# A change to a kernel

A Trainium2 kernel in raw Bass. Each change is traced through the code before it is run; then its result is given, and at the end why.

## The inputs

From the reference program:

~~~python
kernel_name = 'mk_metaformer_d1_conv_nchw384_r2_16ce35'
~~~

The reference program's inputs, by name, type and shape:

~~~text
x: float32 [16, 192, 32, 32]
L0_conv_temperature: float32 [8, 1, 1]
L0_conv_qkv_w: float32 [576, 192]
L0_conv_qkv_b: float32 [576]
L0_conv_proj_w: float32 [192, 192]
L0_conv_proj_b: float32 [192]
L0_ffn_gate_w: float32 [192, 4]
L0_ffn_gate_b: float32 [4]
L0_ffn_w1: float32 [4, 192, 768]
L0_ffn_b1: float32 [4, 768]
L0_ffn_w2: float32 [4, 768, 192]
L0_ffn_b2: float32 [4, 192]
~~~

## The kernel

This version passes the check below. Parts that the changes do not touch are left out, as marked.

~~~python
from contextlib import ExitStack
import concourse.bass as bass
from concourse import mybir
F32 = mybir.dt.float32
F16 = mybir.dt.float16
I32 = mybir.dt.int32
ALU = mybir.AluOpType
ACT = mybir.ActivationFunctionType
AX = mybir.AxisListType
B, C, NTOK = 16, 192, 1024
NH, HD = 8, 24
P = 128
HC = C // 2
NT = NTOK // P
HALF = 512
QKV = 3 * C
QCOLS = QKV // 2
NE, HID = 4, 4 * C
WJ = (QKV + C) // HC
PROJ = QKV + NE
WCOLS = PROJ + C + NE
WSCALE = 64.0
OSCALE = 16.0
# ... lines 24 to 30 stand in the diff
ID, GATE, MEAN, RSTD, ROW = C, C + 1, C + 3, C + 4, C + 8
PACK1, PACK2 = 5 * HID // 2, NK * C
BIAS1 = PACK1 + PACK2
BIAS2 = BIAS1 + NK
PACK = BIAS2 + C
WPIECES = 5
WUNIT = 12
EXP_RANGE = 60.0
KROWS = 4 * HD
REP_Q, REP_K = 16 * 4, 16 * 6
SROWS = KROWS + 2
GH = NH // 2
UNITS = NH * NT
PVS = 2 * UNITS // GH
PHASE = UNITS // 4
PV_UNITS = [GH * p + at for p in range(UNITS // GH) for at in ((6, 7) if p % (PHASE // GH) == 0 else (5, 7))]
TAKE_AT = 3
BANKS = 3
PRING = 8
QRING = 2
QKRING = 4
LN1_EPS, LN2_EPS, NORM_EPS = 1e-6, 1e-5, 1e-12
MAGIC = 1597463007.0
PRODUCTS = [(0, 0, P), (1, 1, P), (2, 2, P), (0, 3, P), (1, 4, P)]
class Steps:
    def __init__(self, eng, sem, base=0):
        self.eng, self.sem, self.base, self.n = eng, sem, base, 0
    def mark(self, ins):
        ins.then_inc(self.sem, 1)
        self.n += 1
        return self.n
    def wait(self, n):
        self.eng.wait_ge(self.sem, self.base + n)
    def now(self, ins):
        self.wait(self.mark(ins))
def rsqrt(eng, steps, v, y, t, part):
    if part == 0:
        rsqrt_guess(eng, steps, v, y, t)
    steps.now(eng.scalar_tensor_tensor(t, y, -0.5, y, ALU.mult, ALU.mult))
    steps.now(eng.tensor_tensor(t, t, v, ALU.mult))
    steps.now(eng.scalar_tensor_tensor(y, t, 1.5, y, ALU.add, ALU.mult))
def rsqrt_guess(eng, steps, v, y, t):
    steps.now(eng.tensor_scalar(t.bitcast(I32), v.bitcast(I32), 1, None, ALU.logical_shift_right))
    steps.now(eng.tensor_scalar(y.bitcast(I32), t.bitcast(I32), -1.0, MAGIC, ALU.mult, ALU.add))
def mean_and_var(eng, steps, stats, mean, var, t, eps, done=None):
    steps.mark(eng.tensor_tensor(mean, stats[:, :, 1], stats[:, :, 4], ALU.add))
    steps.mark(eng.tensor_tensor(t, stats[:, :, 1], stats[:, :, 4], ALU.subtract))
    steps.now(eng.tensor_tensor(var, stats[:, :, 2], stats[:, :, 5], ALU.add))
    steps.mark(eng.tensor_scalar(mean, mean, 0.5, 0.0, ALU.mult, ALU.add))
    steps.mark(eng.tensor_scalar(t, t, 0.5, 0.0, ALU.mult, ALU.add))
    steps.now(eng.tensor_scalar(var, var, 1.0 / C, eps, ALU.mult, ALU.add))
    steps.now(eng.tensor_tensor(t, t, t, ALU.mult))
    last = eng.tensor_tensor(var, var, t, ALU.add)
    if done is None:
        steps.now(last)
    else:
        last.then_inc(done, 1)
class Mlp:
    def __init__(self, nc, ctx):
        def sb(name, shape, dt=F32):
            return ctx.enter_context(nc.sbuf_tensor(name, shape, dt))
        self.ident = sb("ident", [P, P])
        self.ident16 = sb("ident16", [P, P], F16)
        self.table = sb("table", [P, 3, NTILE], I32)
        self.s_bl = ctx.enter_context(nc.semaphore("m_b_load"))
        self.s_load = ctx.enter_context(nc.semaphore("m_w_load"))
        self.s_split = ctx.enter_context(nc.semaphore("m_w_split"))
        self.s_pack = ctx.enter_context(nc.semaphore("m_w_pack"))
        self.rows = nc.dram_tensor("sorted_rows", [NPAIR * CAP, ROW], F32, kind="Internal").ap()
        self.pack = nc.dram_tensor("expert_pack", [NE, P, PACK], F32, kind="Internal").ap()
        self.y_tokens = nc.dram_tensor("y_tokens", [B * NTOK + TROWS, C], F32, kind="Internal").ap()
    def stage(self, nc, ctx):
        def sb(name, shape, dt=F32):
            return ctx.enter_context(nc.sbuf_tensor(name, shape, dt))
        even = sb("even", [P, 2 * NH * NTOK], F16)
        self.w1_flat = even[:, 0:NE * 5 * HID]
        self.w1 = self.w1_flat.rearrange("p (e s n) -> p e s n", e=NE, s=5)
        self.stacks_even = even[0:SROWS, :].rearrange("p (a h n) -> p a h n", a=2, h=NH)
        heads = sb("heads", [P, NE * 2 * NK * C], F16)
        self.w2_flat = heads[:, :]
        self.w2 = self.w2_flat.rearrange("p (e s k c) -> p e s k c", e=NE, s=2, k=NK)
# ... lines 112 to 145 left out
    def load_expert(self, sp, e, w1, w2):
        for s, (lo, hi, at) in enumerate(((0, P, 0), (P, C, 0), (64, C, 0))):
            sp.dma_start(self.stage1[at:at + hi - lo, s, :], w1[e, lo:hi, :]).then_inc(self.s_load, 16)
        sp.dma_start(self.stage1[64:P, 1, :], w1[e, 0:64, :]).then_inc(self.s_load, 16)
        sp.dma_start(self.stage2[:, :, :], w2[e].rearrange("(k p) c -> p k c", p=P)).then_inc(self.s_load, 16)
    def split_piece(self, dve, e, i):
        w1, w2, a, b = self.w1, self.w2, self.stage1, self.stage2
        if i == 0:
            dve.wait_ge(self.s_load, 80 * (e + 1))
        if i < 2:
            dst, src = ((w1[:, e, 0:3, :], a[:, :, :]), (w2[:, e, 0, :, :], b[:, :, :]))[i]
# ... lines 157 to 160 left out
        if i == 3:
            dve.memset(w1[64:P, e, 4, :], 0.0)
        src, hi, lo = ((a[:, 0, :], w1[:, e, 0, :], w1[:, e, 3, :]),
                       (a[0:64, 1, :], w1[0:64, e, 1, :], w1[0:64, e, 4, :]),
                       (b[:, :, :], w2[:, e, 0, :, :], w2[:, e, 1, :, :]))[i - 2]
# ... lines 166 to 235 left out
def attention_phase(nc, ctx, mlp, mlp_args, x, temp, qkv_w, qkv_b, proj_w, proj_b, x1_tokens):
    def sb(name, shape, dt=F32):
        return ctx.enter_context(nc.sbuf_tensor(name, shape, dt))
    def sem(name):
        return ctx.enter_context(nc.semaphore(name))
    x_img = x.rearrange("b (k c) h w -> b c k (h w)", k=2)
    mlp.stage(nc, ctx)
# ... lines 243 to 263 left out
    xn_t = sb("xn_t", [P, 2, 3, P], F16)
# ... lines 265 to 277 left out
    rows = sb("rows", [P, NT, ROW])
    rows_x1, rows_mean, rows_rstd, rows_id = rows[:, :, 0:C], rows[:, :, MEAN], rows[:, :, RSTD], rows[:, :, ID]
# ... lines 280 to 309 left out
    index = sb("index", [P, NT], I32)
    scatter_ok = sb("scatter_ok", [P, 1])
    iota_i = sb("iota_i", [P, NT], I32)
    iota_t = sb("iota_t", [P, NTILE])
# ... lines 314 to 316 left out
    ntile_i = sb("ntile_i", [P, NPAIR], I32)
# ... lines 318 to 322 left out
    tile_d, tile_in, tile_v = (flat[:, i * NTOK:i * NTOK + NTILE * NPAIR].rearrange("p (i c) -> p i c", c=NPAIR) for i in range(3))
    tile_row, tile_a, tile_b = (flat[:, (3 + i) * NTOK:(3 + i) * NTOK + NTILE] for i in range(3))
# ... lines 325 to 327 left out
    ps_s = ctx.enter_context(nc.psum_tensor("ps_s", [P, 2, 2, HALF], F32))
    ps_o = ctx.enter_context(nc.psum_tensor("ps_o", [P, HALF], F32))
    ps_m = ctx.enter_context(nc.psum_tensor("ps_m", [P, BANKS, HALF], F32))
# ... lines 331 to 347 left out
    with nc.Block() as block:
        @block.sync
        def _(sp):
            wv = qkv_w.rearrange("(j r) c -> r j c", r=HC)
            wp = proj_w.rearrange("(j r) c -> r j c", r=HC)
            sp.dma_start(temps[:, :], temp.rearrange("h a b -> (a b) h").to_broadcast([P, NH])).then_inc(s_temps, 16)
            for lo in (0, C):
                sp.dma_start(w_src[:, 0:6, lo:lo + C], wv).then_inc(s_wload, 16)
                sp.dma_start(w_src[:, 6:WJ, lo:lo + C], wp).then_inc(s_wload, 16)
# ... lines 357 to 365 left out
            for c in range(NPAIR):
                sp.dma_start(mlp.rows[c * CAP:c * CAP + TROWS, :].rearrange("(p s) w -> p s w", s=SLOT),
                             rows[:, 0:SLOT, :]).then_inc(s_filled, 16)
        @block.scalar
        def _(act):
            gate_w, gate_b, w1, b1, w2, b2 = mlp_args
# ... lines 372 to 379 left out
        def _(pool):
# ... lines 381 to 394 left out
            fill.mark(pool.memset(rows[:, :, :], 0.0))
            fill.now(pool.iota(iota_i[:, 0:SLOT], pattern=[[1, SLOT]], base=B * NTOK, channel_multiplier=SLOT))
            fill.now(pool.tensor_copy(rows[:, 0:SLOT, ID], iota_i[:, 0:SLOT]))
# ... lines 398 to 409 left out
            own.now(pool.iota(iota_t[:, :], pattern=[[1, NTILE]], base=0, channel_multiplier=0,
# ... lines 411 to 413 left out
            for i in range(2):
                spare = B * NTOK + i * P
                pool.dma_start(mlp.y_tokens[spare:spare + P, :], rows[:, 0, 0:C]).then_inc(s_scatter[i], 8 * NT)
        @block.tensor
        def _(pe):
# ... lines 419 to 421 left out
            for s, lo in ((0, 0), (1, P), (2, 64)):
                for j in range(0, WJ, 4):
                    if n >= 2:
                        pe.wait_ge(s_wt_free, n - 1)
                    for i in range(4):
                        mm = pe.transpose(ps_m[:, n % 2, i * HC:(i + 1) * HC], w_src[:, j + i, lo:lo + P], ident[0:HC, 0:HC])
                    mm.then_inc(s_wt, 1)
# ... lines 429 to 431 left out
            for k in range(2):
                mm = pe.matmul(ps_s[:, 0, 0, 0:NE], ones[0:HC, :], mlp.half_g[:, k, :], start=(k == 0), stop=(k == 1))
            mm.then_inc(s_wg, 1)
            pe.wait_ge(s_wgc, 1)
            for s, lo in ((0, 0), (1, P), (2, 64)):
                for k in range(2):
                    mm = pe.matmul(ps_s[:, (s + 1) // 2, (s + 1) % 2, 0:NE], w_src[:, WJ - 2 + k, lo:lo + P],
                                   mlp.half_g[:, k, :], start=(k == 0), stop=(k == 1))
                mm.then_inc(s_wg, 1)
            for k in range(2):
                mm = pe.matmul(ps_o[:, 0:NE], ones[0:HC, :], bias_gx[:, k, :], start=(k == 0), stop=(k == 1))
            mm.then_inc(s_wg, 1)
        @block.vector
        def _(dve):
# ... lines 446 to 461 left out
            for s in range(3):
                for j in range(0, WJ, 4):
                    dve.wait_ge(s_wt, n + 1)
                    lo, hi = j * HC, (j + 4) * HC
                    if hi <= QKV:
                        mm = dve.tensor_scalar(w_f32[:, s, lo:hi], ps_m[:, n % 2, 0:hi - lo], WSCALE, None, ALU.mult)
                    else:
                        dve.tensor_scalar(w_f32[:, s, lo:QKV], ps_m[:, n % 2, 0:QKV - lo], WSCALE, None, ALU.mult)
                        mm = dve.tensor_scalar(w_f32[:, s, PROJ:PROJ + C], ps_m[:, n % 2, QKV - lo:hi - lo], WSCALE, None,
                                               ALU.mult)
                    mm.then_inc(s_wt_free, 1)
# ... lines 473 to 540 left out
    def place_heads(sp, nxt, pair):
        r, cols = pair % 2, slice(2 * pair * P, 2 * (pair + 1) * P)
        half = NH // 2
        for j in range(2):
            for at in (0, 2 * HD):
                sp.dma_start(stacks[nxt][at:at + 2 * HD, 0, j:NH:2, cols],
                             heads_t[2 * HD * j:2 * HD * (j + 1), r, 0:half, :]).then_inc(s_rep_q[r], 16)
        for j in range(2):
            for at, lo, n in ((0, 0, 2 * HD), (2 * HD, HD, HD), (3 * HD, 0, HD)):
                lo += 2 * HD * j
                sp.dma_start(stacks[nxt][at:at + n, 1, j:NH:2, cols],
                             heads_t[lo:lo + n, r, half:NH, :]).then_inc(s_rep_k[r], 16)
    def sp_image(sp, img, par):
        if not isinstance(img, int) or img + 2 < B:
            sp.wait_ge(s_job, jobs_before(img) + jobs_of(img).index(("x", NT - 1)) + 1)
            nxt = img + 2 if isinstance(img, int) else (img + 2) % B
            sp.dma_start(x_in[:, :, :], x_img[nxt]).then_inc(s_x, 16)
# ... lines 558 to 573 left out
    def scores(pe, img, par, u):
# ... lines 575 to 587 left out
        for i in range(2):
            m = 2 * pair + i
            mm = pe.matmul(ps_s[:, u % 2, i, :], stacks[par][:, 1, h, m * P:(m + 1) * P],
                           stacks[par][:, 0, h, f * HALF:(f + 1) * HALF], start=True, stop=True)
        mm.then_inc(s_scores, 1)
    def pv(pe, img, par, k):
# ... lines 594 to 599 left out
        for j in range(GH):
            mm = pe.matmul(ps_o[32 * j:32 * j + 32, :], v_aug[:, par, m, g * GH + j, :],
                           probs[:, (GH * p + j) % PRING, i * HALF:(i + 1) * HALF], start=(m == 0), stop=(m == NT - 1))
        mm.then_inc(s_pv, 1)
    def products(pe, out, rows_t, cols):
        for i, (c, w, rows) in enumerate(PRODUCTS):
            mm = pe.matmul(out, rows_t[0:rows, c, :], w_all[0:rows, w, cols], start=(i == 0), stop=(i == 4))
        return mm
    def pe_job(pe, img, par, n, job):
        kind, t = job
        bank = job_bank(img, par, n)
# ... lines 611 to 619 left out
        if kind == "x":
            if t == 0:
                pe.wait_ge(s_x, 16 * (img + 2))
            for k in range(2):
                mm = pe.transpose(bank[:, k * HC:(k + 1) * HC], x_in[:, k, tile], ident[0:HC, 0:HC])
        elif kind == "n":
            pe.wait_ge(s_xn, npre + t + 1)
            b16 = bank.bitcast(F16)
            for k in range(3):
                mm = pe.transpose(b16[:, k * P:(k + 1) * P], xn_split[:, t % 2, k * P:(k + 1) * P], ident16[:, :])
        elif kind in "uv":
# ... lines 631 to 634 left out
            mm = products(pe, bank[:, 0:end - off], xn_t[:, t % 2, :, :], slice(off, end))
        elif kind == "q":
            pe.wait_ge(s_qk, npre + t + 1)
            b16 = bank.bitcast(F16)
            for h in range(NH):
                mm = pe.transpose(b16[0:KROWS, h * P:(h + 1) * P],
                                  qk_split[:, t % QRING, 2 * h:2 * h + 2, :].rearrange("p h n -> p (h n)"), ident16[:, :])
        elif kind == "a":
            if t == 0:
                pe.wait_ge(s_o, 4 * img)
            for g in range(2):
                mm = pe.transpose(bank[:, g * P:(g + 1) * P], o_sb[:, 1 - par, g, tile], ident[:, :])
        elif kind == "b":
            pe.wait_ge(s_o_lo, NT * (img - 1) + t + 1)
            b16 = bank.bitcast(F16)
            for k in range(3):
                mm = pe.transpose(b16[:, k * P:(k + 1) * P], o_split[:, t % 2, k * P:(k + 1) * P], ident16[:, :])
        elif kind == "r":
            pe.wait_ge(s_count, routes(img)[-1 if t else 0][1])
            pe.matmul(bank[:, 0:NPAIR], before16[:, :], counts[:, 0:NPAIR], start=True, stop=False)
            mm = pe.matmul(bank[:, 0:NPAIR], ones16[:, :], counts[:, NPAIR:2 * NPAIR], start=False, stop=True)
        elif kind == "z":
            pe.wait_ge(s_carry, B + 1)
            mm = pe.matmul(bank[:, 0:NPAIR], ones16[:, :], counts[:, NPAIR:2 * NPAIR], start=True, stop=True)
        else:
            wait_taken(pe, img, ("b", t))
            mm = products(pe, bank[:, 0:C + NE], o_t[:, t % 2, :, :], slice(PROJ, WCOLS))
        mm.then_inc(s_job, 1)
    def pe_image(pe, img, par, attend=True):
# ... lines 664 to 674 left out
    def act_image(act, img, par, attend=True):
        n = 0
        for u in range(UNITS):
# ... lines 678 to 687 left out
            for kind, t in jobs_at(img, u):
# ... lines 689 to 691 left out
                if scalar and kind in "nb":
                    act.activation((xn_t if kind == "n" else o_t)[:, t % 2, :, :].rearrange("p k n -> p (k n)"),
# ... lines 694 to 706 left out
    def dve_job(dve, img, par, n, job, pre, post, route):
        kind, t = job
        done = jobs_before(img, False) + count(img, jobs_of(img)[:n], False)
        bank = job_bank(img, par, n)
# ... lines 711 to 713 left out
        nxt = 1 - par
# ... lines 715 to 724 left out
        elif kind == "v":
            dve.tensor_scalar(gx[:, t, :], bank[:, QCOLS:QCOLS + NE], 1.0 / WSCALE, None, ALU.mult)
            dve.scalar_tensor_tensor(v_aug[:, nxt, t, :, 0:HD], bank[:, HC:HC + C].rearrange("p (h d) -> p h d", d=HD),
# ... lines 728 to 761 left out
        else:
# ... lines 763 to 767 left out
            dve.scalar_tensor_tensor(dots[:, t, :], bank[:, C:C + NE], scale, gx_res[:, nxt, t, :], ALU.mult, ALU.add)
            dve.scalar_tensor_tensor(rows_x1[:, t, :], bank[:, 0:C], scale, x_res[:, nxt, t, :],
# ... lines 770 to 818 left out
    def row_pairs(dve, number, route):
# ... lines 820 to 823 left out
        route.mark(dve.tensor_tensor(rows[:, :, GATE:GATE + 2], pick[:, :, :], gates[:, :, 0:4:3], ALU.add))
        dve.tensor_scalar(rows_id, rows_id, 1.0 * NTOK, None, ALU.add).then_inc(s_rows, 1)
    def tile_table(dve, bank, route):
        by_tile = lambda v: v.unsqueeze(1).to_broadcast([P, NTILE, NPAIR])
        number = iota_t[:, :].unsqueeze(2).to_broadcast([P, NTILE, NPAIR])
        dve.tensor_copy(held[:, :], bank[:, 0:NPAIR]).then_inc(s_job_done, 1)
        dve.wait_ge(s_job_done, jobs_before(B, False) + count(B, jobs_of(B), False))
        route.mark(dve.tensor_scalar(last_row[:, :], held[:, :], -1.0 * TROWS, None, ALU.add))
        route.now(dve.tensor_scalar(ntile[:, :], held[:, :], TROWS - 1.0, None, ALU.add))
        route.now(dve.tensor_copy(ntile_i[:, :], ntile[:, :]))
        route.now(dve.tensor_scalar(ntile_i[:, :], ntile_i[:, :], TROWS.bit_length() - 1, None, ALU.logical_shift_right))
# ... lines 835 to 840 left out
        route.now(dve.scalar_tensor_tensor(tile_d, tile_d, 1.0 * TROWS, by_tile(last_row[:, :]), ALU.mult, ALU.min))
# ... lines 842 to 889 left out
    def pool_image(pool, img, par):
        for u in range(UNITS):
            for at, number in routes(img):
# ... lines 893 to 899 left out
                if u in at["put"]:
                    t = at["put"].index(u)
                    pool.indirect_dma_start(mlp.rows[:, :], bass.IndirectOffsetOnAxis(ap=index[:, t:t + 1], axis=0),
                                            rows[:, t, :], None).then_inc(s_scatter[2 * t // NT], 16)
# ... lines 904 to 922 left out
    def dve_image(dve, img, par, attend=True):
# ... lines 924 to 940 left out
            if isinstance(img, int) and img == B - 1 and WUNIT <= u and (u % WUNIT) < WPIECES and u // WUNIT <= NE:
                if u == WUNIT:
                    dve.wait_ge(s_probs, UNITS * (B - 1))
                    dve.wait_ge(s_sumsq, NT * B)
                    dve.wait_ge(s_qk, NT * B)
                    for r in range(2):
                        dve.wait_ge(s_rep_q[r], 2 * REP_Q * B)
                        dve.wait_ge(s_rep_k[r], 2 * REP_K * B)
                    dve.wait_ge(s_job, jobs_before(B - 1))
                mlp.split_piece(dve, u // WUNIT - 1, u % WUNIT)
            for at, number in routes(img):
                for stage, step in (("stats", row_stats), ("logits", row_logits), ("ranks", row_ranks), ("gates", row_gates),
                                    ("classes", row_classes), ("pairs", row_pairs)):
                    if u == at[stage]:
                        step(dve, number, route)
            if has_pre(img):
                if u == GX_AT:
                    wait_taken(dve, img, ("c" if has_post(img) else "v", NT - 1))
                    pre.now(dve.tensor_tensor(std[:, :], var[:, :], rstd[:, :], ALU.mult))
                    pre.now(dve.tensor_tensor(gx[:, :, :], gx[:, :, :], std[:, :].unsqueeze(2).to_broadcast([P, NT, NE]),
                                              ALU.mult))
                    pre.now(dve.tensor_tensor(gx_res[:, 1 - par, :, :], gx[:, :, :],
                                              const_gx[:, :].unsqueeze(1).to_broadcast([P, NT, NE]), ALU.add))
                if u == X_UNITS[-1] + 1:
                    wait_taken(dve, img, ("x", NT - 1))
                    mean_and_var(dve, pre, stats, mean[:, :], var[:, :], tmp8[:, :], LN1_EPS, s_var)
                if u == ROUNDS[0] - 3:
                    for t in range(2):
                        split_rows(dve, img, t, pre)
                r = sum(first <= u for first in ROUNDS) - 1
                v = u - ROUNDS[r]
                if v == 1 and 0 <= r < NT:
                    head_norms(dve, img, r, pre)
                if v in (0, 2, 3) and 0 < r <= NT:
                    split_heads(dve, img, r - 1, pre, (0, 2, 3).index(v))
                if v == 3 and 0 <= r and r + 2 < NT:
                    split_rows(dve, img, r + 2, pre)
        if has_post(img):
            assert post.n == POST_STEPS, post.n
        table = TABLE_STEPS if isinstance(img, int) and img == B else 0
        assert route.n == ROUTE_STEPS * len(routes(img)) + table, route.n
        if has_pre(img):
            assert pre.n == PRE_STEPS, (pre.n, PRE_STEPS)
    with nc.Block() as block:
        @block.sync
        def _(sp):
            sp_image(sp, -1, 1)
            sp_image(sp, 0, 0)
            for img in range(1, B):
                sp_image(sp, img, img % 2)
            sp_image(sp, B, 0)
            sp.wait_ge(mlp.s_pack, 16 * (NE * (NK + 1) + 2 * NE))
        @block.tensor
        def _(pe):
            pe_image(pe, -1, 1, attend=False)
            pe_image(pe, 0, 0)
            for img in range(1, B):
                pe_image(pe, img, img % 2)
            pe_image(pe, B, 0, attend=False)
        @block.scalar
        def _(act):
            act_image(act, -1, 1, attend=False)
            act_image(act, 0, 0)
            for img in range(1, B):
                act_image(act, img, img % 2)
            act_image(act, B, 0, attend=False)
        @block.gpsimd
        def _(pool):
            pool_image(pool, -1, 1)
            pool_image(pool, 0, 0)
            for img in range(1, B):
                pool_image(pool, img, img % 2)
            pool_image(pool, B, 0)
            for half in s_scatter:
                pool.wait_ge(half, 8 * NT * (B + 1))
        @block.vector
        def _(dve):
            dve_image(dve, -1, 1, attend=False)
            dve_image(dve, 0, 0)
            for img in range(1, B):
# ... lines 1021 to 1030 stand in the diff
    with ExitStack() as inner:
        expert_stage(nc, inner, mlp)
    with ExitStack() as inner:
        output_stage(nc, inner, mlp, out)
def expert_stage(nc, ctx, mlp):
    def sb(name, shape, dt=F32):
        return ctx.enter_context(nc.sbuf_tensor(name, shape, dt))
    def sem(name):
        return ctx.enter_context(nc.semaphore(name))
    ident16 = mlp.ident16
    packs = sb("packs", [P, 2, 2, PACK])
    rows = sb("tile_rows", [P, 2, SLOT, ROW])
    xn = sb("m_xn", [P, SLOT, C])
    xn_split = sb("m_xn_split", [P, SLOT, 2 * C], F16)
    xn_t = sb("m_xn_t", [P, 2, 3, TROWS], F16)
# ... lines 1046 to 1056 stand in the diff
    s_xn = sem("m_xn")
    s_job = sem("m_job")
    s_job_done = sem("m_job_done")
    s_w1 = sem("m_h")
    s_gelu = sem("m_gelu")
    s_h = sem("m_hsplit")
    s_w2 = sem("m_y")
    s_acc0 = sem("m_acc0")
    s_acc = sem("m_acc")
    s_pre = sem("m_pre")
    s_own = sem("m_own")
    s_zero = sem("m_zero")
    s_token = sem("m_token")
    s_put = sem("m_put")
    def w1(par, slot, w, k):
        plane = packs[:, par, slot, 0:PACK1].bitcast(F16).rearrange("p (s n) -> p s n", s=5)
        return plane[:, w, k * P:(k + 1) * P]
    def w2(par, slot, w, k):
        return packs[:, par, slot, PACK1:BIAS1].bitcast(F16).rearrange("p (s k c) -> p s k c", s=2, k=NK)[:, w, k, :]
    def bias1(par, slot, k):
        return packs[:, par, slot, BIAS1 + k:BIAS1 + k + 1]
    def bias2(par, slot):
        return packs[:, par, slot, BIAS2:PACK]
    def has_next(tile):
        return not isinstance(tile, int) or tile + 1 < NTILE
    def has_last(tile):
        return not isinstance(tile, int) or tile >= 1
    def loaded(tile):
        return 16 * (tile // 2 + 1)
    def load_rows(sp, i):
        first = sp.value_load(mlp.table[0:1, 0, i:i + 1], min_val=0, max_val=NPAIR * CAP - TROWS)
        sp.dma_start(rows[:, i % 2, :, :],
                     mlp.rows[bass.ds(first, TROWS), :].rearrange("(p s) w -> p s w", s=SLOT)).then_inc(s_row[i % 2], 16)
    def load_pack(sp, i, slot):
        e = sp.value_load(mlp.table[0:1, 1 + slot, i:i + 1], min_val=0, max_val=NE - 1)
        sp.dma_start(packs[:, i % 2, slot, :],
                     mlp.pack[bass.ds(e, 1), :, :].rearrange("a p w -> (a p) w")).then_inc(s_pack[i % 2][slot], 16)
    def first_product(pe, tile, par, n):
        slot, k = n // NK, n % NK
        if n == 0:
            pe.wait_ge(s_job_done, SLOT * (tile + 1))
        if k == 0:
            pe.wait_ge(s_pack[par][slot], loaded(tile))
# ... lines 1100 to 1106 stand in the diff
        slot, k = n // NK, n % NK
        pe.wait_ge(s_h, STEPS * tile + n + 1)
        if k == 0 and not (isinstance(tile, int) and tile == 0):
            pe.wait_ge(s_acc, 2 * tile - 1 + slot)
        for t in range(SLOT):
# ... lines 1112 to 1118 stand in the diff
    def transposes(pe, tile, t):
        if t == 0:
            pe.wait_ge(s_xn, tile + 2)
        if not (isinstance(tile, int) and tile == -1 and t == 0):
            pe.wait_ge(s_job_done, SLOT * (tile + 1) + t)
        b16 = ps_j[:, :].bitcast(F16)
        for k in range(3):
            mm = pe.transpose(b16[:, k * P:(k + 1) * P], xn_split[:, t, k * P:(k + 1) * P], ident16[:, :])
        mm.then_inc(s_job, 1)
    def pe_tile(pe, tile, par, main=True):
        for n in range(STEPS):
            if main:
                first_product(pe, tile, par, n)
            if n >= LAG and main:
                second_product(pe, tile, par, n - LAG)
            elif n < LAG and has_last(tile):
                second_product(pe, tile - 1, 1 - par, STEPS - LAG + n)
            if has_next(tile) and N_AT <= n < N_AT + SLOT:
                transposes(pe, tile, n - N_AT)
    def act_tile(act, tile, par):
        for n in range(STEPS):
            slot, k = n // NK, n % NK
# ... lines 1141 to 1158 stand in the diff
            if has_last(tile) and n == SCATTER_ROWS_AT:
                wait_rows(pool, tile - 1)
            if main:
# ... lines 1162 to 1168 stand in the diff
    def add_expert(dve, tile, par, slot, own):
        dve.wait_ge(s_w2, STEPS * tile + (slot + 1) * NK)
        if slot and not (isinstance(tile, int) and tile == 0):
            dve.wait_ge(s_put, 16 * SLOT * tile)
        for t in range(SLOT):
            ins = dve.scalar_tensor_tensor((y_sb if slot else acc)[:, par, t, :],
                                           ps_y[:, slot, t // 2, (t % 2) * C:(t % 2 + 1) * C],
                                           gate_w[:, par, t, slot:slot + 1], acc[:, par, t, :], ALU.mult, ALU.add)
            if t < SLOT - 1:
                own.mark(ins)
        ins.then_inc(s_acc, 1)
        dve.wait_ge(s_acc, 2 * tile + slot + 1)
    def start_acc(dve, tile, nxt, pre):
        for slot in range(2):
            dve.wait_ge(s_pack[nxt][slot], loaded(tile + 1))
        for slot in range(2):
            for t in range(SLOT):
                ins = dve.scalar_tensor_tensor(acc[:, nxt, t, :], bias2(nxt, slot), rows[:, nxt, t, GATE + slot:GATE + slot + 1],
                                               acc[:, nxt, t, :] if slot else rows[:, nxt, t, 0:C], ALU.mult, ALU.add)
                if slot == 0 or t < SLOT - 1:
                    pre.mark(ins)
            if slot == 0:
                pre.wait(pre.n)
        ins.then_inc(s_acc0, 1)
        dve.wait_ge(s_acc0, tile + 2)
    def dve_tile(dve, tile, par, main=True):
        nxt = 1 - par
        pre = Steps(dve, s_pre, TILE_PRE_STEPS * (tile + 1))
        own = Steps(dve, s_own, 0)
        for n in range(STEPS):
            if n == ADD_AT[1] and has_last(tile):
                add_expert(dve, tile - 1, nxt, 1, own)
            if n == ADD_AT[0] and main:
                add_expert(dve, tile, par, 0, own)
            if not has_next(tile):
                continue
            if n == XN_AT:
                dve.wait_ge(s_row[nxt], loaded(tile + 1))
                if not (isinstance(tile, int) and tile == -1):
                    dve.wait_ge(s_xn, tile + 1)
                for t in range(SLOT):
                    pre.mark(dve.tensor_scalar(xn[:, t, :], rows[:, nxt, t, 0:C], rows[:, nxt, t, MEAN:MEAN + 1],
                                               rows[:, nxt, t, RSTD:RSTD + 1], ALU.subtract, ALU.mult))
                pre.wait(pre.n)
            if n == CAST_AT:
                pre.now(dve.tensor_copy(xn_split[:, :, 0:C], xn[:, :, :]))
            if n == SUB_AT:
                dve.tensor_tensor(xn_split[:, :, C:2 * C], xn[:, :, :], xn_split[:, :, 0:C],
                                  ALU.subtract).then_inc(s_xn, 1)
                pre.now(dve.tensor_scalar(gate_w[:, nxt, :, :], rows[:, nxt, :, GATE:GATE + 2], 1.0 / WSCALE, None, ALU.mult))
            if N_AT <= n < N_AT + SLOT:
                t = n - N_AT
                dve.wait_ge(s_job, SLOT * (tile + 1) + t + 1)
                dve.tensor_copy(xn_t[:, nxt, :, t * P:(t + 1) * P],
                                ps_j[:, :].bitcast(F16)[:, 0:3 * P].rearrange("p (k n) -> p k n", k=3)).then_inc(s_job_done, 1)
# ... lines 1224 to 1232 stand in the diff
    with nc.Block() as block:
        @block.sync
        def _(sp):
            for i in range(2):
                load_rows(sp, i)
                for slot in range(2):
                    load_pack(sp, i, slot)
            for i in range(NTILE - 2):
                sp.wait_ge(s_acc0, i + 1)
                sp.wait_ge(s_token, i + 1)
                load_rows(sp, i + 2)
                for slot in range(2):
                    sp.wait_ge(s_w2, STEPS * i + NK * (slot + 1))
                    load_pack(sp, i + 2, slot)
# ... lines 1247 to 1289 stand in the diff
        return ctx.enter_context(nc.sbuf_tensor(name, shape, dt))
    def sem(name):
        return ctx.enter_context(nc.semaphore(name))
    y_img = mlp.y_tokens[0:B * NTOK, :].rearrange("(b p t) c -> b p t c", p=P, t=NT)
    out_img = out.rearrange("b (k c) h w -> b c k (h w)", k=2)
    y_in = sb("y_in", [P, OUT_BUFS, NT, C])
    y_out = sb("y_out", [HC, 2, 2, NTOK])
    ps_t = ctx.enter_context(nc.psum_tensor("ps_t", [P, OUT_BANKS, 512], F32))
    s_in = [sem(f"o_in{i}") for i in range(OUT_BUFS)]
    s_t = sem("o_t_ready")
    s_dve, s_act = sem("o_dve"), sem("o_act")
    s_out = [sem("o_out0"), sem("o_out1")]
    GROUPS = NT // 2
    def load(sp, b):
        sp.dma_start(y_in[:, b % OUT_BUFS, :, :], y_img[b]).then_inc(s_in[b % OUT_BUFS], 16)
    def evict(eng, copy, b, q, done):
        eng.wait_ge(s_t, GROUPS * b + q + 1)
        if b >= 2 and q < 2:
            eng.wait_ge(s_out[b % 2], 16 * (b // 2))
        n = GROUPS * b + q
        copy(y_out[:, b % 2, :, q * 2 * P:(q + 1) * 2 * P],
             ps_t[0:HC, n % OUT_BANKS, :].rearrange("p (k n) -> p k n", k=2)).then_inc(done, 1)
    with nc.Block() as block:
        @block.sync
        def _(sp):
            for b in range(OUT_BUFS):
                load(sp, b)
            for b in range(B):
                sp.wait_ge(s_dve, 2 * (b + 1))
                sp.wait_ge(s_act, 2 * (b + 1))
                sp.dma_start(out_img[b], y_out[:, b % 2, :, :]).then_inc(s_out[b % 2], 16)
                if b + OUT_BUFS < B:
                    sp.wait_ge(s_t, GROUPS * (b + 1))
                    load(sp, b + OUT_BUFS)
            for s in s_out:
                sp.wait_ge(s, 16 * (B // 2))
        @block.tensor
        def _(pe):
            for b in range(B):
                pe.wait_ge(s_in[b % OUT_BUFS], 16 * (b // OUT_BUFS + 1))
                for q in range(GROUPS):
                    n = GROUPS * b + q
                    if n >= OUT_BANKS:
                        pe.wait_ge((s_dve, s_act)[q % 2], (n - OUT_BANKS) // 2 + 1)
                    for s in range(2):
                        for k in range(2):
                            mm = pe.transpose(ps_t[0:HC, n % OUT_BANKS, k * 2 * P + s * P:k * 2 * P + (s + 1) * P],
                                              y_in[:, b % OUT_BUFS, 2 * q + s, k * HC:(k + 1) * HC], mlp.ident[:, :])
                    mm.then_inc(s_t, 1)
        @block.vector
        def _(dve):
            for b in range(B):
                for q in range(0, GROUPS, 2):
                    evict(dve, dve.tensor_copy, b, q, s_dve)
        @block.scalar
        def _(act):
            for b in range(B):
                for q in range(1, GROUPS, 2):
                    evict(act, lambda o, i: act.activation(o, i, ACT.Copy), b, q, s_act)
_INS = ['x', 'L0_conv_temperature', 'L0_conv_qkv_w', 'L0_conv_qkv_b', 'L0_conv_proj_w', 'L0_conv_proj_b',
        'L0_ffn_gate_w', 'L0_ffn_gate_b', 'L0_ffn_w1', 'L0_ffn_b1', 'L0_ffn_w2', 'L0_ffn_b2']
_OUTS = [((B, C, 32, 32), 'float32')]
def metaformer_block(nc, x, temp, qkv_w, qkv_b, proj_w, proj_b, gate_w, gate_b, w1, b1, w2, b2, out, x1_tokens=None):
    if x1_tokens is None:
        x1_tokens = nc.dram_tensor("x1_tokens", [B * NTOK, C], F32, kind="Internal").ap()
    mlp_args = (gate_w, gate_b, w1, b1, w2, b2)
    with ExitStack() as both:
        mlp = Mlp(nc, both)
        with ExitStack() as ctx:
            attention_phase(nc, ctx, mlp, mlp_args, x, temp, qkv_w, qkv_b, proj_w, proj_b, x1_tokens)
        with ExitStack() as ctx:
            mlp_phase(nc, ctx, mlp, x1_tokens, out)
def kernel(**inputs):
    import numpy as _np
    import concourse.bacc as _bacc
    from concourse.bass_utils import run_bass_kernel_spmd as _run
    nc = _bacc.Bacc("TRN2", target_bir_lowering=False, num_devices=1)
    arrays, args = {}, []
    for name in _INS:
        a = _np.ascontiguousarray(inputs[name])
# ... lines 1370 to 1377 left out
~~~

## The check

Each version is built for the chip and then run in the instruction-level simulator with its race detector on. The run must end, and the outputs must be finite and agree with the reference within bounds. A version can fail by a data race, a semaphore race, a deadlock, NaN or inf, wrong values, a read of memory that it has not written, or a refusal by the build. The simulator fills memory that was never written with NaN and refuses most reads of bytes that still belong to an earlier tile.

## Change 1, to the kernel above

~~~diff
--- before.py
+++ after.py
@@ -24,7 +24,7 @@
 NK = HID // P
 PAIRS = [(a, b) for a in range(NE) for b in range(a + 1, NE)]
 NPAIR = len(PAIRS)
-SLOT = 4
+SLOT = 2
 TROWS = SLOT * P
 CAP = B * NTOK
 NTILE = (B * NTOK + NPAIR * (TROWS - 1)) // TROWS
@@ -1021,10 +1021,10 @@
                 dve_image(dve, img, img % 2)
             dve_image(dve, B, 0, attend=False)
 STEPS = 2 * NK
-LAG = 2
-HBUF, HSPLIT = 3, 4
-XN_AT, CAST_AT, SUB_AT, N_AT = 3, 4, 5, 6
-ACC_AT, ADD_AT, SCATTER_ROWS_AT = 9, (8, 2), 4
+LAG = 4
+HBUF, HSPLIT, TBUF = 5, 8, 3
+XN_AT, CAST_AT, SUB_AT, N_AT = 2, 3, 5, 7
+ACC_AT, ADD_AT, SCATTER_ROWS_AT = 9, (10, 4), 6
 TILE_PRE_STEPS = 3 * SLOT + 1
 OUT_BUFS, OUT_BANKS = 4, 8
 def mlp_phase(nc, ctx, mlp, x1_tokens, out):
@@ -1046,11 +1046,11 @@
     h_f32 = sb("h_f32", [P, HBUF, TROWS])
     h_split = sb("h_split", [P, HSPLIT, 2, TROWS], F16)
     gate_w = sb("gate_w", [P, 2, SLOT, 2])
-    token = sb("token", [P, 2, SLOT], I32)
+    token = sb("token", [P, TBUF, SLOT], I32)
     acc = sb("acc", [P, 2, SLOT, C])
     y_sb = sb("y_sb", [P, 2, SLOT, C])
-    ps_h = ctx.enter_context(nc.psum_tensor("ps_h", [P, HBUF, TROWS], F32))
-    ps_y = ctx.enter_context(nc.psum_tensor("ps_y", [P, 2, 2, 512], F32))
+    ps_h = ctx.enter_context(nc.psum_tensor("ps_h", [P, HBUF, 512], F32))
+    ps_y = ctx.enter_context(nc.psum_tensor("ps_y", [P, 2, SLOT // 2, 512], F32))
     ps_j = ctx.enter_context(nc.psum_tensor("ps_j", [P, 512], F32))
     s_row = [sem("m_row_even"), sem("m_row_odd")]
     s_pack = [[sem("m_low_even"), sem("m_high_even")], [sem("m_low_odd"), sem("m_high_odd")]]
@@ -1100,7 +1100,7 @@
         if not (isinstance(tile, int) and STEPS * tile + n < HBUF):
             pe.wait_ge(s_gelu, STEPS * tile + n - HBUF + 1)
         for i, (c, w, rows_k) in enumerate(PRODUCTS):
-            mm = pe.matmul(ps_h[:, n % HBUF, :], w1(par, slot, w, k), xn_t[0:rows_k, par, c, :],
+            mm = pe.matmul(ps_h[:, (STEPS * tile + n) % HBUF, 0:TROWS], w1(par, slot, w, k), xn_t[0:rows_k, par, c, :],
                            start=(i == 0), stop=(i == 4))
         mm.then_inc(s_w1, 1)
     def second_product(pe, tile, par, n):
@@ -1112,7 +1112,7 @@
             y = ps_y[:, slot, t // 2, (t % 2) * C:(t % 2 + 1) * C]
             tok = slice(t * P, (t + 1) * P)
             for i, (hp, wp) in enumerate(((0, 0), (0, 1), (1, 0))):
-                mm = pe.matmul(y, h_split[:, n % HSPLIT, hp, tok], w2(par, slot, wp, k),
+                mm = pe.matmul(y, h_split[:, (STEPS * tile + n) % HSPLIT, hp, tok], w2(par, slot, wp, k),
                                start=(k == 0 and i == 0 and t % 2 == 0), stop=(k == NK - 1 and i == 2),
                                skip_group_check=True)
         mm.then_inc(s_w2, 1)
@@ -1141,18 +1141,18 @@
             act.wait_ge(s_w1, STEPS * tile + n + 1)
             if not (isinstance(tile, int) and STEPS * tile + n < HSPLIT):
                 act.wait_ge(s_w2, STEPS * tile + n - HSPLIT + 1)
-            act.activation(h_split[:, n % HSPLIT, 0, :], ps_h[:, n % HBUF, :], ACT.Gelu, bias=bias1(par, slot, k),
+            act.activation(h_split[:, (STEPS * tile + n) % HSPLIT, 0, :], ps_h[:, (STEPS * tile + n) % HBUF, 0:TROWS], ACT.Gelu, bias=bias1(par, slot, k),
                            scale=1.0 / WSCALE)
             if not (isinstance(tile, int) and STEPS * tile + n < HBUF):
                 act.wait_ge(s_h, STEPS * tile + n - HBUF + 1)
-            act.activation(h_f32[:, n % HBUF, :], ps_h[:, n % HBUF, :], ACT.Gelu, bias=bias1(par, slot, k),
+            act.activation(h_f32[:, (STEPS * tile + n) % HBUF, :], ps_h[:, (STEPS * tile + n) % HBUF, 0:TROWS], ACT.Gelu, bias=bias1(par, slot, k),
                            scale=1.0 / WSCALE).then_inc(s_gelu, 1)
     def wait_rows(pool, tile):
         pool.wait_ge(s_acc, 2 * (tile + 1))
         pool.wait_ge(s_token, tile + 1)
         pool.wait_ge(s_put, 16 * SLOT * (tile + 1))
     def put_rows(pool, tile, par, t):
-        pool.indirect_dma_start(mlp.y_tokens[:, :], bass.IndirectOffsetOnAxis(ap=token[:, par, t:t + 1], axis=0),
+        pool.indirect_dma_start(mlp.y_tokens[:, :], bass.IndirectOffsetOnAxis(ap=token[:, tile % TBUF, t:t + 1], axis=0),
                                 y_sb[:, par, t, :], None).then_inc(s_put, 16)
     def pool_tile(pool, tile, par, main=True):
         for n in range(STEPS):
@@ -1162,7 +1162,7 @@
                 pool.wait_ge(s_gelu, STEPS * tile + n + 1)
                 if not (isinstance(tile, int) and STEPS * tile + n < HSPLIT):
                     pool.wait_ge(s_w2, STEPS * tile + n - HSPLIT + 1)
-                pool.tensor_tensor(h_split[:, n % HSPLIT, 1, :], h_f32[:, n % HBUF, :], h_split[:, n % HSPLIT, 0, :],
+                pool.tensor_tensor(h_split[:, (STEPS * tile + n) % HSPLIT, 1, :], h_f32[:, (STEPS * tile + n) % HBUF, :], h_split[:, (STEPS * tile + n) % HSPLIT, 0, :],
                                    ALU.subtract).then_inc(s_h, 1)
             if has_last(tile) and SCATTER_ROWS_AT <= n < SCATTER_ROWS_AT + SLOT:
                 put_rows(pool, tile - 1, 1 - par, n - SCATTER_ROWS_AT)
@@ -1224,9 +1224,9 @@
             if n == ACC_AT:
                 start_acc(dve, tile, nxt, pre)
             if n == ACC_AT + 1:
-                if not (isinstance(tile, int) and tile < 1):
-                    dve.wait_ge(s_put, 16 * SLOT * (tile + 1))
-                dve.tensor_copy(token[:, nxt, :], rows[:, nxt, :, ID]).then_inc(s_token, 1)
+                if tile + 1 >= TBUF:
+                    dve.wait_ge(s_put, 16 * SLOT * (tile + 3 - TBUF))
+                dve.tensor_copy(token[:, (tile + 1) % TBUF, :], rows[:, nxt, :, ID]).then_inc(s_token, 1)
                 dve.wait_ge(s_token, tile + 2)
         if has_next(tile):
             assert pre.n == TILE_PRE_STEPS, pre.n
@@ -1247,43 +1247,27 @@
         @block.tensor
         def _(pe):
             pe_tile(pe, -1, 1, main=False)
-            pe_tile(pe, 0, 0)
-            with pe.Fori(0, NTILE // 2 - 1) as i:
-                for k in range(2):
-                    pe_tile(pe, i * 2 + 1 + k, 1 - k)
-            pe_tile(pe, NTILE - 2, 1)
-            pe_tile(pe, NTILE - 1, 0)
+            for tile in range(NTILE):
+                pe_tile(pe, tile, tile % 2)
             pe_tile(pe, NTILE, 1, main=False)
         @block.scalar
         def _(act):
-            act_tile(act, 0, 0)
-            with act.Fori(0, NTILE // 2 - 1) as i:
-                for k in range(2):
-                    act_tile(act, i * 2 + 1 + k, 1 - k)
-            act_tile(act, NTILE - 2, 1)
-            act_tile(act, NTILE - 1, 0)
+            for tile in range(NTILE):
+                act_tile(act, tile, tile % 2)
         @block.gpsimd
         def _(pool):
             pool.memset(y_sb[:, 1, 0, :], 0.0).then_inc(s_zero, 1)
             pool.wait_ge(s_zero, 1)
             pool.dma_start(mlp.y_tokens[B * NTOK:B * NTOK + P, :], y_sb[:, 1, 0, :]).then_inc(s_put, 16 * SLOT)
-            pool_tile(pool, 0, 0)
-            with pool.Fori(0, NTILE // 2 - 1) as i:
-                for k in range(2):
-                    pool_tile(pool, i * 2 + 1 + k, 1 - k)
-            pool_tile(pool, NTILE - 2, 1)
-            pool_tile(pool, NTILE - 1, 0)
+            for tile in range(NTILE):
+                pool_tile(pool, tile, tile % 2)
             pool_tile(pool, NTILE, 1, main=False)
             pool.wait_ge(s_put, 16 * SLOT * (NTILE + 1))
         @block.vector
         def _(dve):
             dve_tile(dve, -1, 1, main=False)
-            dve_tile(dve, 0, 0)
-            with dve.Fori(0, NTILE // 2 - 1) as i:
-                for k in range(2):
-                    dve_tile(dve, i * 2 + 1 + k, 1 - k)
-            dve_tile(dve, NTILE - 2, 1)
-            dve_tile(dve, NTILE - 1, 0)
+            for tile in range(NTILE):
+                dve_tile(dve, tile, tile % 2)
             dve_tile(dve, NTILE, 1, main=False)
 def output_stage(nc, ctx, mlp, out):
     def sb(name, shape, dt=F32):
~~~

### Trace

1. Diff, hunk by hunk.
   - `SLOT` goes 4 to 2, so `TROWS` is 256 and `NTILE` = (16384 + 6·255)//256 = 17914//256 = 69 (it was 37).
   - `LAG` 4, `HBUF` 5, `HSPLIT` 8 and `TBUF` 3, with new step positions: xn 2, cast 3, sub 5, transposes 7–8, adds 10 and 4, scatter 6–7.
   - `token` gets `TBUF` slots; `ps_h` is [P,5,512], `ps_y` [P,2,1,512].
   - `ps_h`, `h_f32` and `h_split` are indexed by `STEPS * tile + n`; `token` by tile % 3 with a new `s_put` wait.
   - The `Fori` loops of four engines become Python loops over 69 tiles.

2. Derived sizes. `TILE_PRE_STEPS` = 7. The marks on `pre` are 2 (xn), 1 (cast), 1 (gate) and 2·2−1 = 3 (start_acc), total 7, so the assert holds. The shift `TROWS.bit_length() - 1` is 8, right for 256. `tile_d` takes 69·6 = 414 columns, below its `NTOK` stride of 1024.

3. Fill rows and spare tokens. Identifiers run from 16384 over 128·2 values, up to 16639. `y_tokens` has 16384 + 256 rows, so all are in bounds. The two spare stores cover `spare` = 16384 and 16512, 128 rows each, ending exactly at the tensor's end. The fill DMA writes 256 rows per pair, as much as one tile reads. The clamp of a class shorter than a tile, and the treatment of unused tiles, are in lines left out.

4. Space. PSUM: `ps_h` 5 banks, `ps_y` 2, `ps_j` 1, eight in all, exactly the 16 KiB per partition. In the expert stage, `h_f32` goes 6144 to 5120 bytes, `h_split` stays 8·2·256·2 = 8192, and row buffers halve. In the attention stage `table` grows by 3·32·4 = 384 bytes and `iota_t` by 128; that total cannot be formed from the printed lines.

5. PSUM accumulation in `ps_y`. For t = 0 the first matmul starts the group; for t = 1 `start` is false on columns 192–383 of the same bank. The Trainium skill's PSUM page says the starting matmul clears the written-bits of the whole bank in its quadrants, so t = 1 first overwrites and then accumulates. There are 384 columns, under 512, and the two slots have separate banks.

6. The `ps_h` ring. With idx = 12·tile + n, the first product waits `s_gelu` ≥ idx−4 before writing slot idx % 5. At tile 1, n = 0: idx 12, slot 2, previous user 7, wait 8, which is the gelu of 7. For idx 0–4 the guard skips the wait on unused slots. Both activations read the bank, and the increment rides on the second on an in-order queue. TensorE and ScalarE therefore stay in different banks.

7. The `h_split` and `h_f32` rings. ACT at idx 8 waits `s_w2` ≥ 1, the second product of idx 0, and writes slot 0. `h_f32` at idx 5 waits `s_h` ≥ 1, Pool's read of idx 0. Pool waits `s_gelu` ≥ idx+1, then the same `s_w2` wait. The second product of tile−1, called with n = 8..11, uses 12·(tile−1)+n and waits `s_h` of that index; slots match on all three engines. 12 is not a multiple of 8 or 5, so does any user keep the old n % index? ACT, Pool and both products are all changed in the diff.

8. The `token` ring. DVE at tile writes slot (tile+1)%3; the previous occupant is tile−2. The initial y store gives `s_put` 32, and puts of tile j complete at 32·(j+2). So the needed value is 32·tile, and the line waits `16 * SLOT * (tile + 3 - TBUF)` = 32·tile. At tile 2: slot 0, wait 64, puts of tile 0. For tile −1, 0 and 1 the slots are fresh. Last write: tile 67 into 68 % 3 = 2, and `put_rows` of 68 reads slot 2 after `s_token` ≥ 69.

9. Could puts of another tile meet that `s_put` wait early? Puts of tile−1 are issued after `wait_rows(tile-1)` has waited for 32·tile, so every scatter counted below it is complete. The same covers `y_sb`: slot 1 at tile waits 32·tile, the puts of tile−2. The final wait 32·70 equals 32·(68+2).

10. DVE step order in one tile. At n = 4 `add_expert(tile-1, 1)` reads `gate_w[nxt]` and `acc[nxt]`; gate is overwritten at n = 5 and acc at n = 9, both later. `xn` at n = 2 waits `s_xn` ≥ tile+1, the prior subtract. `xn_split` is rewritten from n = 3, after DVE's `s_job` waits of the previous tile covered both transposes. `xn_t[nxt]` is written after transposes that follow every first product of tile−1 on TensorE, whose matmuls complete in order.

11. PE side with `LAG` 4. At n = 4 the slot 0 product waits `s_acc` ≥ 2·tile−1, from DVE tile−1 n = 10. At n = 10 the slot 1 product waits 2·tile, from DVE tile n = 4, which needs `s_w2` 12·tile, reached at PE n = 3. DVE n = 10 needs 12·tile+6, reached at PE n = 9. PE n = 7 needs `s_xn` from DVE n = 5, and PE n = 8 needs the eviction at DVE n = 7. Each dependence points backward.

12. Pool at n = 6 stops for `s_acc` ≥ 2·tile before issuing h(6). DVE n = 4 needs at PE only the products through n = 3 of this tile, whose values are idx up to 12·tile−1. Their `s_h` came from Pool in tile−1. ACT may run ahead to its ring limits and then waits. No cycle.

13. Row and pack prefetch. `load_rows(i + 2)` waits `s_acc0` and `s_token` ≥ i+1. DVE reads the buffer at n = 2, 5, 9 and 10 of tile i−1, all earlier or equal. `load_pack` waits for all second products of the slot, which imply gelu and first products; bias2 was read before `s_acc0`. DVE tile i at n = 2 needs rows i+1, released by tile i−2 n = 10 and by PE tile i−1 n = 3 through the queue order on sync. That closes.

14. The unroll. Trips are −1, 0..68, 69 with parity tile % 2; tile 68 has parity 0, and the tail calls use par 1, so `1 - par` = 0 matches. Act has no tail and needs none. Removing `Fori` removes no explicit wait in the body, and every `isinstance` guard now sees an int; none skips a wait beyond the first fills. Sync was already unrolled, so its loads grow from 37 to 69 tiles.

15. Weighing. No fault follows from the printed lines. The riskiest new access is the `token` write into a slot that scatters still read, closed by `dve.wait_ge(s_put, 16 * SLOT * (tile + 3 - TBUF))`. What remains open is about 512 bytes more in the attention stage and the hidden table lines. The forecast is a pass.

Verdict before the run: it passes the check (chance of passing: 83 in 100).

### Result

The version passed the check. It also gave the right result on a Trainium2 chip.

## Why change 1 passed

A near version failed with a data race:

~~~text
PsumBankConflict: PSUM bank conflict (core 0): Activation READ(ps_h) and the earlier PE WRITE(ps_h) both use PSUM bank 0, partitions 0-31, and nothing orders them: the earlier instruction is PE instruction #8511 and engine Activation is only synchronized with PE instructions through #8490.
Prior Instruction I-28932 :  PE Matmult out=[dt.float32@ps_h_set:[[2560, 128], [1, 256]]] in=[dt.float16@m_xn_t_set+768:[[1536, 128], [1, 256]], dt.float16@packs_set+15384:[[26160, 128], [1, 128]]] start_tensor_calc=False stop_tensor_calc=False tile_size=(128, 128) tile_position=(0, 0) 
[cut]
~~~

From that version to this one (the hunks that bear on the fault; 2 others are left out):

~~~diff
--- before.py
+++ after.py
@@ -1101,5 +1101,5 @@
             pe.wait_ge(s_gelu, STEPS * tile + n - HBUF + 1)
         for i, (c, w, rows_k) in enumerate(PRODUCTS):
-            mm = pe.matmul(ps_h[:, n % HBUF, 0:TROWS], w1(par, slot, w, k), xn_t[0:rows_k, par, c, :],
+            mm = pe.matmul(ps_h[:, (STEPS * tile + n) % HBUF, 0:TROWS], w1(par, slot, w, k), xn_t[0:rows_k, par, c, :],
                            start=(i == 0), stop=(i == 4))
         mm.then_inc(s_w1, 1)
@@ -1142,9 +1142,9 @@
             if not (isinstance(tile, int) and STEPS * tile + n < HSPLIT):
                 act.wait_ge(s_w2, STEPS * tile + n - HSPLIT + 1)
-            act.activation(h_split[:, n % HSPLIT, 0, :], ps_h[:, n % HBUF, 0:TROWS], ACT.Gelu, bias=bias1(par, slot, k),
+            act.activation(h_split[:, (STEPS * tile + n) % HSPLIT, 0, :], ps_h[:, (STEPS * tile + n) % HBUF, 0:TROWS], ACT.Gelu, bias=bias1(par, slot, k),
                            scale=1.0 / WSCALE)
             if not (isinstance(tile, int) and STEPS * tile + n < HBUF):
                 act.wait_ge(s_h, STEPS * tile + n - HBUF + 1)
-            act.activation(h_f32[:, n % HBUF, :], ps_h[:, n % HBUF, 0:TROWS], ACT.Gelu, bias=bias1(par, slot, k),
+            act.activation(h_f32[:, (STEPS * tile + n) % HBUF, :], ps_h[:, (STEPS * tile + n) % HBUF, 0:TROWS], ACT.Gelu, bias=bias1(par, slot, k),
                            scale=1.0 / WSCALE).then_inc(s_gelu, 1)
     def wait_rows(pool, tile):
~~~

The riskiest edit is the `ps_h` ring. Its waits count steps over all tiles: `pe.wait_ge(s_gelu, STEPS * tile + n - HBUF + 1)` covers the gelu five steps back, since `HBUF` is 5. The code's deciding rule is that the bank index must advance with that count. The passing line uses `ps_h[:, (STEPS * tile + n) % HBUF, 0:TROWS]`: step 12 takes bank 2, last used by step 7, exactly what `s_gelu` ≥ 8 covers.

The near version used `n % HBUF`. `STEPS` is 12, not a multiple of 5, and the index restarts at 0 with each tile. Step 12 then writes bank 0, whose previous user is step 10, while the wait still covers only step 7. The printed operands fit: with offsets in elements, `m_xn_t_set+768` is parity 1 and `packs_set+15384` is plane 3, slot 0, k = 0, the fourth product at n = 0 of an odd tile. If only matmuls are numbered, the last product of the previous tile's n = 10 lies 6+5+6+4 = 21 earlier: #8490. So the activation is likely that n = 10 read; the message as printed does not name its step. It says nothing orders the two on bank 0. The PSUM page calls such an overlap a hardware error. The kernel before the change had `HBUF, HSPLIT = 3, 4`, both dividing 12, so `n % HBUF` was sound there.

The trace in hindsight. The forecast was right. Steps 6 and 7 decided it: they ran step 12 into slot 2, matched it to the wait for step 7, saw that 12 is not a multiple of 8 or 5, and found all the users re-indexed. Step 15 instead named the `token` write as riskiest; its closing wait is correct, but the near failure lay in the rings. The pass settles for this build the space left open in step 4 and the table lines in steps 3 and 15, which rested on left-out code. The separate chip run gave the right result.

To carry over. When a ring's depth changes and its waits count steps across tiles, check that the slot index uses the same running count, or that the depth divides the steps per tile.
